# A change to a kernel

A Trainium2 kernel in Tile. Each change is traced through the code before it is run; then its result is given, and at the end why.

## The inputs

From the reference program:

~~~python
kernel_name = 'mk_adaln_d1_jaxref_r8_43ea11'
~~~

The reference program's inputs, by name, type and shape:

~~~text
L0_attn_x: float32 [4, 512, 256]
L0_attn_wq: float32 [256, 256]
L0_attn_wk: float32 [256, 64]
L0_attn_wv: float32 [256, 64]
L0_attn_wo: float32 [256, 256]
L0_ffn_gate_w: float32 [16, 256]
L0_ffn_expert_up_w: float32 [16, 352, 256]
L0_ffn_expert_down_w: float32 [16, 256, 176]
L0_ffn_shared_up_w: float32 [704, 256]
L0_ffn_shared_down_w: float32 [256, 352]
L0_c: float32 [4, 256]
L0_wmod: float32 [256, 1536]
~~~

## The kernel

This version passes the check below. Parts that the changes do not touch are left out, as marked.

~~~python
import math
from contextlib import ExitStack
import concourse.bass as bass
import concourse.tile as tile
from concourse import mybir
from concourse.bass import ts
from concourse.masks import make_identity
from concourse._compat import with_exitstack
F32 = mybir.dt.float32
BF16 = mybir.dt.bfloat16
AF = mybir.ActivationFunctionType
ALU = mybir.AluOpType
AX = mybir.AxisListType
PSUM = bass.MemoryType.PSUM
P = 128
B, S, D = 4, 512, 256
NT = S // P
KC = D // P
NG, REP, HD = 8, 4, 8
SLOTS = 2
NPK = NG // SLOTS
PH = SLOTS * REP
PT = 3
QK = PT * PT * HD
QKM = QK + PT
VW = HD + 1
E, I, TOPG, TOPK = 16, 176, 2, 4
NGRP = 4
EG = E // NGRP
SI = 2 * I
SCH = [(0, 128), (128, 128), (256, SI - 256)]
LEAD = 1.5
LN_EPS = 1e-5
CAP = B * S + P
NBLK = B * S * TOPK // P + E - 1
XW = D + 1 + E
HC = I // 2
NEG = -3.0e38
# ... lines 39 to 55 left out
):
    nc = tc.nc
    qk_scale = 1.0 / math.sqrt(HD)
    const = ctx.enter_context(tc.tile_pool(name="const", bufs=1))
    x_sb = const.tile([P, B * NT, D], F32, name="x_sb")
    x_r = x.rearrange("(n p) d -> p n d", p=P)
    out_r = out.rearrange("(n p) d -> p n d", p=P)
    nc.sync.dma_start(out=x_sb[:, 0:NT, :], in_=x_r[:, 0:NT, :])
    ident = const.tile([P, P], F32, name="ident")
    make_identity(nc, ident)
    ident_h = const.tile([P, P], BF16, name="ident_h")
    nc.gpsimd.tensor_copy(ident_h, ident)
    seen = const.tile([P, P], BF16, name="seen")
    nc.gpsimd.memset(seen, 0.0)
    nc.gpsimd.affine_select(
        out=seen,
        in_=seen,
# ... lines 73 to 78 left out
    mhalf = const.tile([P, NT], F32, name="mhalf")
    nc.gpsimd.memset(mhalf, -0.5)
    before = const.tile([P, E, E], F32, name="before")
    nc.gpsimd.memset(before, 1.0)
    nc.gpsimd.affine_select(
        out=before,
        in_=before,
# ... lines 86 to 91 left out
    sup_sb = const.tile([P, KC, 2 * SI], F32, name="sup_sb")
    sdown_sb = const.tile([P, len(SCH), D], F32, name="sdown_sb")
    gate_sb = const.tile([P, KC, E], F32, name="gate_sb")
    wo_sb = const.tile([P, KC, D], F32, name="wo_sb")
    mod_t = const.tile([P, KC, 2, B], F32, name="mod_t")
    g_sb = const.tile([P, B, 2, D], F32, name="g_sb")
    m2_sb = const.tile([P, B, 2, D], F32, name="m2_sb")
    h2t = const.tile([P, KC, B * S], F32, name="h2t")
    tri = const.tile([P, P], BF16, name="tri")
    nc.gpsimd.memset(tri, 1.0)
    nc.gpsimd.affine_select(
        out=tri,
        in_=tri,
# ... lines 105 to 110 left out
    ones = const.tile([P, P], BF16, name="ones")
    nc.gpsimd.memset(ones, 1.0)
    def steps_of(name, shape, pattern, base=0, channel=0):
        whole = const.tile(shape, mybir.dt.int32, name=f"{name}_i")
        nc.gpsimd.iota(whole, pattern=pattern, base=base, channel_multiplier=channel)
        t = const.tile(shape, F32, name=name)
        nc.gpsimd.tensor_copy(t, whole)
        return t
    tok = steps_of("tok", [P, B * NT], [[P, B * NT]], channel=1)
    place = steps_of("place", [P, TOPK, E], [[1, TOPK], [0, E]])
    tile_rows = steps_of("tile_rows", [P, B * NT], [[P, B * NT]])
    number = steps_of("number", [P, NBLK], [[1, NBLK]])
    expert = steps_of("expert", [P, E], [[1, E]])
    begin = steps_of("begin", [P, E], [[CAP, E]])
    free = const.tile([P, E], F32, name="free")
    nc.gpsimd.tensor_copy(free, begin)
    blank = const.tile([P, XW], F32, name="blank")
    nc.gpsimd.memset(blank, 0.0)
    nc.gpsimd.tensor_scalar(
        blank[:, D : D + 1], tok[:, 0:1], float(B * S), None, ALU.add
    )
    scratch = ctx.enter_context(
        tc.tile_pool(name="scratch", bufs=1, space=bass.MemoryType.DRAM)
    )
    rows_d = scratch.tile([E * CAP + P, XW], F32, name="rows_d")
    acc_d = [scratch.tile([B * S + P, D], F32, name=f"acc_d{n}") for n in range(2)]
    writes = []
    def write_rows(dma):
        tc.declare_no_dep(dma.ins, group="rows", reason="no two to one row")
        tc.add_to_no_dep_group("rows", dma.ins)
        writes.append(dma.ins)
    work = ctx.enter_context(tc.tile_pool(name="work", bufs=2))
    ps1 = ctx.enter_context(tc.tile_pool(name="ps1", bufs=1, space=PSUM))
    def attention():
        tail = []
        held = []
        with ExitStack() as ectx:
            wts = ectx.enter_context(tc.tile_pool(name="wts", bufs=1))
            wq_sb = wts.tile([P, KC, D], F32, name="wq_sb")
            wk_sb = wts.tile([P, KC, NG * HD], F32, name="wk_sb")
            wv_sb = wts.tile([P, KC, NG * HD], F32, name="wv_sb")
            vaugs = [wts.tile([P, NT, NG, 32], F32, name=f"vaug{n}") for n in range(2)]
            qx = [wts.tile([QKM, PH, S], BF16, name=f"qx{n}") for n in range(3)]
            kx = [wts.tile([QKM, SLOTS, S], BF16, name=f"kx{n}") for n in range(3)]
            ct = wts.tile([P, KC, B], F32, name="ct")
            nc.sync.dma_start(out=ct, in_=c_t.rearrange("(k p) b -> p k b", p=P))
            wmod_sb = wts.tile([P, KC, 6 * D], F32, name="wmod_sb")
            nc.sync.dma_start(out=wmod_sb, in_=wmod.rearrange("(k p) n -> p k n", p=P))
            nc.sync.dma_start(out=wq_sb, in_=wq.rearrange("(k p) n -> p k n", p=P))
            nc.sync.dma_start(out=wk_sb, in_=wk.rearrange("(k p) n -> p k n", p=P))
            nc.sync.dma_start(out=wv_sb, in_=wv.rearrange("(k p) n -> p k n", p=P))
            for t in vaugs:
                nc.gpsimd.memset(t, 0.0)
                for g in range(NG):
                    one = VW * (g % SLOTS) + HD
                    nc.gpsimd.memset(t[:, :, g, one : one + 1], 1.0)
            for t in kx:
                nc.gpsimd.memset(t, -1.0)
            sct = wts.tile([P, KC, B], F32, name="sct")
            nc.scalar.activation(sct, ct, AF.Silu)
            scb = wts.tile([P, KC, B, P], F32, name="scb")
            nc.vector.tensor_copy(scb, sct.unsqueeze(3).to_broadcast([P, KC, B, P]))
            pm = ps1.tile([P, KC, 2, B], F32, name="p1")
            for n in range(KC):
                for w in range(2):
# ... lines 176 to 185 left out
            def modulation(b):
                st = {}
                def project(parts):
                    st["p"] = ps1.tile([P, 2, D], F32, name="p1")
                    held.append(True)
                    for w, part in enumerate(parts):
                        for k in range(KC):
                            nc.tensor.matmul(
                                st["p"][:, w, :],
                                lhsT=scb[:, k, b, :],
                                rhs=wmod_sb[:, k, part * D : (part + 1) * D],
                                start=(k == 0),
                                stop=(k == KC - 1),
                            )
                def gates():
                    held.clear()
                    sign = work.tile([P, 2, D], F32, name="sign", bufs=1)
                    nc.vector.tensor_scalar(sign, st["p"], 0.0, 2.0, ALU.is_ge, ALU.mult)
                    nc.vector.tensor_scalar_add(sign, sign, -1.0)
                    mag = work.tile([P, 2, D], F32, name="mag", bufs=1)
                    nc.vector.tensor_tensor(mag, st["p"], sign, ALU.mult)
                    nc.vector.scalar_tensor_tensor(
                        g_sb[:, b], mag, 0.25, sign, ALU.max, ALU.mult
                    )
                def second():
                    project((3, 4))
                    held.clear()
                    nc.scalar.copy(m2_sb[:, b, 0, :], st["p"][:, 0, :])
                    nc.scalar.add(m2_sb[:, b, 1, :], st["p"][:, 1, :], 1.0)
                return [
                    lambda: project((2, 5)),
                    gates,
                    second,
                ]
            flow = ectx.enter_context(tc.tile_pool(name="flow", bufs=2))
            ps2 = ectx.enter_context(tc.tile_pool(name="ps2", bufs=2, space=PSUM))
            psr = ectx.enter_context(tc.tile_pool(name="psr", bufs=2, space=PSUM))
            psa = ectx.enter_context(tc.tile_pool(name="psa", bufs=1, space=PSUM))
            dram = ectx.enter_context(
                tc.tile_pool(name="dram", bufs=2 * NPK, space=bass.MemoryType.DRAM)
            )
            def layernorm(b):
                st = {}
                def stats():
                    s = work.tile([P, NT, 6], F32, name="bn")
                    mv = work.tile([P, NT, 2], F32, name="mv")
                    for i in range(NT):
                        nc.vector.bn_stats(s[:, i, :], x_sb[:, b * NT + i, :])
                        nc.vector.bn_aggr(mv[:, i, :], s[:, i, :])
                    ve = work.tile([P, NT], F32, name="ve")
                    nc.vector.tensor_scalar_add(ve, mv[:, :, 1], LN_EPS)
                    st.update(mv=mv, ve=ve)
                def root():
                    st["rs"] = work.tile([P, NT], F32, name="rs")
                    nc.gpsimd.tensor_tensor(st["rs"], st["ve"], mhalf, ALU.pow)
                def normalize():
                    xn = work.tile([P, NT, D], F32, name="xn", bufs=1)
                    for i in range(NT):
                        nc.vector.tensor_scalar(
                            xn[:, i, :],
                            x_sb[:, b * NT + i, :],
                            st["mv"][:, i, 0:1],
                            st["rs"][:, i : i + 1],
                            ALU.subtract,
                            ALU.mult,
                        )
                    st["xn"] = xn
                return [stats, root, normalize], st
            ht = {}
            def norm1(b):
                steps, st = layernorm(b)
                def turn(k):
                    if k == 0:
                        ht[b] = flow.tile([P, KC, S], F32, name="ht", bufs=1)
                    pt = ps1.tile([P, S], F32, name="p1")
# ... lines 261 to 275 left out
            def project_v(b):
                pv = ps1.tile([P, NT, NG * HD], F32, name="p1")
# ... lines 278 to 292 left out
            def split(project, n, dst):
                st = {}
                rows = n // len(dst)
                def high():
                    st["p"] = project()
                    held.append(True)
                    st["pt"] = flow.tile([P, PT, S], BF16, name="pt")
                    nc.scalar.copy(st["pt"][:n, 0, :], st["p"])
                def rest():
                    held.clear()
                    st["rest"] = flow.tile([P, S], F32, name="rest")
                    nc.vector.tensor_tensor(
                        st["rest"][:n], st["p"], st["pt"][:n, 0, :], ALU.subtract
                    )
                def mid():
                    nc.scalar.copy(st["pt"][:n, 1, :], st["rest"][:n])
                def low():
                    pt = st["pt"]
                    nc.vector.tensor_tensor(
                        pt[:n, 2, :], st["rest"][:n], pt[:n, 1, :], ALU.subtract
                    )
                    for i, t in enumerate(dst):
                        nc.sync.dma_start(
                            out=t.rearrange("a p t -> p a t"), in_=pt[i * rows : (i + 1) * rows]
                        )
                return high, rest, mid, low
            def project_qk(b):
                def project(w, n):
                    p = ps1.tile([P, S], F32, name="p1")[:n]
                    for k in range(KC):
                        nc.tensor.matmul(
                            p,
                            lhsT=w[:, k, :],
                            rhs=ht[b][:, k, :],
                            start=(k == 0),
                            stop=(k == KC - 1),
                        )
                    return p
                def packs(out, s0, n, rows):
                    name = "qd" if out is qd else "kd"
                    dst = [dram.tile([PT, HD * rows, S], BF16, name=name) for _ in range(n)]
                    for i, t in enumerate(dst):
                        out[s0 + i] = t
                    return dst
                n = NPK // KC
                q0, q1 = [
                    split(
                        lambda m=m: project(wq_sb[:, :, ts(m, P)], P),
                        P,
                        packs(qd, NPK * b + n * m, n, PH),
                    )
                    for m in range(KC)
                ]
                k0 = split(
                    lambda: project(wk_sb, NG * HD), NG * HD, packs(kd, NPK * b, NPK, SLOTS)
                )
                return [
# ... lines 350 to 354 left out
            def both(xs, ys):
                def run(x, y):
                    x()
                    y()
                return [lambda x=x, y=y: run(x, y) for x, y in zip(xs, ys)]
            def load(s):
                q = qd[s].rearrange("a (d h) t -> (a d) h t", d=HD)
                for b in range(PT):
                    k = kd[s][b].rearrange("(d g) t -> d g t", d=HD)
                    nc.sync.dma_start(out=qx[s % 3][ts(b, PT * HD)], in_=q)
                    for a in range(PT):
                        nc.sync.dma_start(out=kx[s % 3][ts(PT * b + a, HD)], in_=k)
            def row_max(s, j, i, r, n):
                w = (i + 1) * P
                pr = psr.tile([P, S], F32, name="pr")[:, : n * w].rearrange(
                    "p (n w) -> p n w", n=n
                )
                for h in range(n):
                    nc.tensor.matmul(
                        pr[:, h, :],
                        lhsT=qx[s % 3][:QK, REP * j + r + h, ts(i, P)],
                        rhs=kx[s % 3][:QK, j, :w],
                        start=True,
                        stop=False,
                        skip_group_check=True,
                    )
                nc.tensor.matmul(
                    pr[:, :, w - P :],
                    lhsT=ident_h,
                    rhs=seen.unsqueeze(1).to_broadcast([P, n, P]),
                    start=False,
                    stop=True,
                    skip_group_check=True,
                )
                if s not in mx:
                    mx[s] = flow.tile([P, NT, PH], F32, name="mx_s")
                c0 = REP * j + r
                nc.vector.tensor_reduce(mx[s][:, i, c0 : c0 + n], pr, AX.X, ALU.max)
            def maxes(s):
                return [
                    (j, i, r, n)
                    for j in range(SLOTS)
                    for i in range(NT)
                    for n in (max(1, NT // (i + 1)),)
                    for r in range(0, REP, n)
                ]
            def shift(s):
                rows = PT * PH
                parts = flow.tile([P, NT, PT, PH], BF16, name="mparts")
                def split_max():
                    m = mx[s]
                    for a in range(PT):
                        nc.vector.tensor_copy(parts[:, :, a, :], m)
                        if a < PT - 1:
                            nc.vector.tensor_tensor(m, m, parts[:, :, a, :], ALU.subtract)
                def place():
                    pm = ps1.tile([P, S], F32, name="p1")
                    for i in range(NT):
                        nc.tensor.matmul(
                            pm[:rows, ts(i, P)],
                            lhsT=parts[:, i].rearrange("p a h -> p (a h)"),
                            rhs=ident_h,
                            start=True,
                            stop=True,
                        )
                    mrow = flow.tile([rows, S], BF16, name="mrow")
                    nc.scalar.copy(mrow, pm[:rows])
                    nc.sync.dma_start(out=qx[s % 3][QK:QKM], in_=mrow)
                return [split_max, place]
            def scores(s, j, c):
                w = S - c * P
                n = min(REP, 2 * S // w)
                exs = [None] * REP
                def step(r):
                    pe = ps2.tile([P, 2 * S], F32, name="p2")
                    room = S if w > S // 2 else w
                    pe = pe[:, : n * room].rearrange("p (n w) -> p n w", n=n)[:, :, :w]
                    for h in range(n):
                        nc.tensor.matmul(
                            pe[:, h, :],
                            lhsT=kx[s % 3][:, j, ts(c, P)],
                            rhs=qx[s % 3][:, REP * j + r + h, c * P :],
                            start=True,
                            stop=True,
                        )
                    ex = flow.tile([P, 2 * S], F32, name="ex", bufs=5)
                    ex = ex[:, : n * w].rearrange("p (n w) -> p n w", n=n)
                    nc.scalar.activation(ex, pe, AF.Exp, scale=qk_scale)
                    nc.gpsimd.affine_select(
                        out=ex[:, :, 0:P],
                        in_=ex[:, :, 0:P],
                        pattern=[[0, n], [1, P]],
                        base=0,
                        channel_multiplier=-1,
                        compare_op=ALU.is_ge,
                        fill=0.0,
                    )
                    for h in range(n):
                        exs[r + h] = ex[:, h, :]
                return [lambda r=r: step(r) for r in range(0, REP, n)], exs
            def weigh(s, j, c, exs, pa):
                b, n = divmod(s, NPK)
                w = S - c * P
                for r in range(REP):
                    nc.tensor.matmul(
                        pa[32 * r : 32 * r + 32, c * P :],
                        lhsT=vaugs[b % 2][:, c, SLOTS * n + j, :],
                        rhs=exs[r],
                        start=(j == 0 and c == 0),
                        stop=(j == SLOTS - 1 and c == NT - 1),
                        skip_group_check=True,
                    )
            def finish(s, pa):
                b, n = divmod(s, NPK)
                m = SLOTS
                st = {}
                def evacuate():
                    yr = work.tile([P, S], F32, name="yr", bufs=1)
                    nc.scalar.copy(yr, pa)
                    st["yr"] = yr
                def divide():
                    pt = ps1.tile([P, NT, P], F32, name="p1")
                    for i in range(NT):
                        nc.tensor.transpose(pt[:, i, :], st["yr"][:, ts(i, P)], ident)
                    pv = pt.rearrange("p i (r d) -> p i r d", d=32)[:, :, :, 0 : m * VW]
                    pv = pv.rearrange("p i r (j d) -> p i r j d", d=VW)
                    rc = work.tile([P, NT, REP, m], F32, name="rc")
                    nc.vector.reciprocal(rc, pv[:, :, :, :, HD])
                    if n == 0:
                        ys[b] = work.tile([P, NT, D], F32, name="y")
                    c0 = n * REP * SLOTS * HD
                    yv = ys[b][:, :, c0 : c0 + REP * m * HD]
                    yv = yv.rearrange("p i (r j d) -> p i r j d", r=REP, d=HD)
                    for i in range(NT):
                        nc.vector.tensor_tensor(
                            yv[:, i],
                            pv[:, i, :, :, 0:HD],
                            rc[:, i].unsqueeze(3).to_broadcast([P, REP, m, HD]),
                            ALU.mult,
                        )
                return evacuate, divide
            def after(b):
                st = {}
                def turn(k):
                    if k == 0:
                        st["yt"] = work.tile([P, KC, S], F32, name="yt", bufs=1)
                    pt = ps1.tile([P, S], F32, name="p1")
                    for i in range(NT):
                        nc.tensor.transpose(pt[:, ts(i, P)], ys[b][:, i, ts(k, P)], ident)
                    nc.scalar.copy(st["yt"][:, k, :], pt)
                def project(half):
                    po = ps1.tile([P, 2, D], F32, name="p1")
                    for j in range(2):
                        for k in range(KC):
                            nc.tensor.matmul(
                                po[:, j, :],
                                lhsT=st["yt"][:, k, ts(2 * half + j, P)],
                                rhs=wo_sb[:, k, :],
                                start=(k == 0),
                                stop=(k == KC - 1),
                            )
                    ao = work.tile([P, 2, D], F32, name="ao")
                    nc.vector.tensor_tensor(
                        ao, po, g_sb[:, b, 0:1, :].to_broadcast([P, 2, D]), ALU.mult
                    )
                    st[half] = ao
                def add(half):
                    xs = x_sb[:, b * NT + 2 * half : b * NT + 2 * half + 2, :]
                    nc.gpsimd.tensor_tensor(xs, xs, st[half], ALU.add)
                return [
                    *[lambda k=k: turn(k) for k in range(KC)],
                    *[lambda h=h, f=f: f(h) for h in range(NT // 2) for f in (project, add)],
                    *norm2(b),
                ]
            def rank(vals, n, m, tag, rk=None):
                vi = vals.unsqueeze(3).to_broadcast([P, n, m, m])
                vj = vals.unsqueeze(2).to_broadcast([P, n, m, m])
                gt = work.tile([P, n, m, m], F32, name=f"gt{tag}", bufs=1)
                nc.vector.tensor_tensor(gt, vj, vi, ALU.is_gt)
                eq = work.tile([P, n, m, m], F32, name=f"eq{tag}", bufs=1)
                nc.vector.tensor_tensor(eq, vj, vi, ALU.is_equal)
                nc.vector.tensor_tensor(
                    eq, eq, before[:, 0:m, 0:m].unsqueeze(1).to_broadcast([P, n, m, m]), ALU.mult
                )
                nc.vector.tensor_tensor(gt, gt, eq, ALU.add)
                if rk is None:
                    rk = work.tile([P, n, m], F32, name=f"rk{tag}")
                nc.vector.tensor_reduce(rk, gt, AX.X, ALU.add)
                return rk
            def norm2(b):
                steps, ln = layernorm(b)
                st = {}
                def modulate(i):
                    if i == 0:
                        st["row"] = work.tile([P, NT, XW], F32, name="row", bufs=1)
                    h = st["row"][:, i, 0:D]
                    nc.gpsimd.tensor_tensor(h, ln["xn"][:, i, :], m2_sb[:, b, 1, :], ALU.mult)
                    nc.gpsimd.tensor_tensor(h, h, m2_sb[:, b, 0, :], ALU.add)
                def turn(k):
                    pt = ps1.tile([P, S], F32, name="p1")
                    for i in range(NT):
                        nc.tensor.transpose(pt[:, ts(i, P)], st["row"][:, i, ts(k, P)], ident)
                    nc.scalar.copy(h2t[:, k, ts(b, S)], pt)
                def logits():
                    st["pl"] = ps1.tile([P, NT, E], F32, name="p1")
                    held.append(True)
                    for i in range(NT):
                        for k in range(KC):
                            nc.tensor.matmul(
                                st["pl"][:, i, :],
                                lhsT=h2t[:, k, b * S + i * P : b * S + (i + 1) * P],
                                rhs=gate_sb[:, k, :],
                                start=(k == 0),
                                stop=(k == KC - 1),
                            )
                def less_max():
                    held.clear()
                    mx = work.tile([P, NT], F32, name="mx")
                    nc.vector.tensor_reduce(mx, st["pl"], AX.X, ALU.max)
                    st["sc"] = work.tile([P, NT, E], F32, name="sc")
                    nc.vector.tensor_tensor(
                        st["sc"], st["pl"], mx.unsqueeze(2).to_broadcast([P, NT, E]), ALU.subtract
                    )
                def exps():
                    nc.scalar.activation(st["sc"], st["sc"], AF.Exp)
                def softmax():
                    sc = st["sc"]
                    sm = work.tile([P, NT], F32, name="sm")
                    nc.vector.tensor_reduce(sm, sc, AX.X, ALU.add)
                    nc.vector.reciprocal(sm, sm)
                    nc.vector.tensor_tensor(
                        sc, sc, sm.unsqueeze(2).to_broadcast([P, NT, E]), ALU.mult
                    )
                def groups():
                    sc = st["sc"].rearrange("p i (g e) -> p (i g) e", e=EG)
                    gs = work.tile([P, NT, NGRP], F32, name="gs")
                    nc.vector.tensor_reduce(gs.rearrange("p i g -> p (i g)"), sc, AX.X, ALU.max)
                    rk = rank(gs, NT, NGRP, "g")
                    nc.vector.tensor_scalar(rk, rk, float(TOPG), None, ALU.is_lt)
                    nc.vector.tensor_tensor(
                        sc,
                        sc,
                        rk.rearrange("p i g -> p (i g)")
                        .unsqueeze(2)
                        .to_broadcast([P, NT * NGRP, EG]),
                        ALU.mult,
                    )
                    st["rk"] = work.tile([P, NT, E], F32, name="rk")
                    st["cw"] = work.tile([P, NT, E], F32, name="cw")
                def experts(i):
                    sc = st["sc"][:, i : i + 1, :]
                    rk = st["rk"][:, i : i + 1, :]
                    rank(sc, 1, E, "e", rk)
                    nc.vector.scalar_tensor_tensor(
                        st["cw"][:, i : i + 1, :], rk, float(TOPK), sc, ALU.is_lt, ALU.mult
                    )
                def weights():
                    cw = st["cw"]
                    sm = work.tile([P, NT], F32, name="sm")
                    nc.vector.tensor_reduce(sm, cw, AX.X, ALU.add)
                    nc.vector.tensor_scalar_add(sm, sm, 1e-20)
                    nc.vector.reciprocal(sm, sm)
                    nc.vector.tensor_tensor(
                        st["row"][:, :, D + 1 :],
                        cw,
                        sm.unsqueeze(2).to_broadcast([P, NT, E]),
                        ALU.mult,
                    )
                    nc.vector.tensor_copy(
                        st["row"][:, :, D : D + 1], tok[:, ts(b, NT)].unsqueeze(2)
                    )
                    st["sel"] = work.tile([P, NT, E], BF16, name="sel")
                    nc.vector.tensor_scalar(st["sel"], st["rk"], float(TOPK), None, ALU.is_lt)
                def count():
                    st["pc"] = ps1.tile([P, NT + 1, E], F32, name="p1")
                    held.append(True)
                    for i in range(NT + 1):
                        for j in range(min(i + 1, NT)):
                            nc.tensor.matmul(
                                st["pc"][:, i, :],
                                lhsT=tri if i == j else ones,
                                rhs=st["sel"][:, j, :],
                                start=(j == 0),
                                stop=(j == min(i, NT - 1)),
                            )
                def slots():
                    held.clear()
                    pc = st["pc"]
                    at = work.tile([P, NT, E], F32, name="at")
                    nc.vector.tensor_tensor(
                        at, pc[:, 0:NT, :], free.unsqueeze(1).to_broadcast([P, NT, E]), ALU.add
                    )
                    nc.vector.tensor_tensor(free, free, pc[:, NT, :], ALU.add)
                    st["slot"] = work.tile([P, NT, TOPK], mybir.dt.uint32, name="slot")
                    slot = work.tile([P, NT, TOPK], F32, name="slot_f")
                    for i in range(NT):
                        is_kth = work.tile([P, TOPK, E], F32, name="is_kth")
                        nc.vector.tensor_tensor(
                            is_kth,
                            st["rk"][:, i : i + 1, :].to_broadcast([P, TOPK, E]),
                            place,
                            ALU.is_equal,
                        )
                        nc.vector.tensor_tensor(
                            is_kth,
                            is_kth,
                            at[:, i : i + 1, :].to_broadcast([P, TOPK, E]),
                            ALU.mult,
                        )
                        nc.vector.tensor_reduce(slot[:, i, :], is_kth, AX.X, ALU.add)
                    nc.vector.tensor_copy(st["slot"], slot)
                def scatter(i):
                    for k in range(TOPK):
                        write_rows(
                            nc.gpsimd.indirect_dma_start(
                                out=rows_d,
                                out_offset=bass.IndirectOffsetOnAxis(
                                    ap=st["slot"][:, i, k : k + 1], axis=0
                                ),
                                in_=st["row"][:, i, :],
                                in_offset=None,
                            )
                        )
                return [
                    *steps,
                    *[lambda i=i: modulate(i) for i in range(NT)],
                    *[lambda k=k: turn(k) for k in range(KC)],
                    logits,
                    less_max,
                    exps,
                    softmax,
                    groups,
                    *[lambda i=i: experts(i) for i in range(NT)],
                    weights,
                    count,
                    slots,
                    *[lambda i=i: scatter(i) for i in range(NT)],
                ]
            for step in norm1(0):
# ... lines 694 to 696 left out
            for b in range(1, B):
                nc.sync.dma_start(
                    out=x_sb[:, b * NT : (b + 1) * NT, :], in_=x_r[:, b * NT : (b + 1) * NT, :]
                )
            nc.sync.dma_start(out=gate_sb, in_=gate_t.rearrange("(k p) n -> p k n", p=P))
            nc.sync.dma_start(out=sup_sb, in_=sup_t.rearrange("(k p) n -> p k n", p=P))
            for n, (r0, rows) in enumerate(SCH):
                nc.sync.dma_start(out=sdown_sb[:rows, n, :], in_=sdown_t[r0 : r0 + rows, :])
            nc.sync.dma_start(out=wo_sb, in_=wo.rearrange("(k p) n -> p k n", p=P))
            ns = B * NPK
            units = [(s, m) for s in range(ns) for m in maxes(s)]
            cols = sum((m[1] + 1) * m[3] for m in maxes(0))
            given = 0
            def row_maxes(upto):
                nonlocal given
                done = []
                while units and given < upto * cols:
                    s, m = units.pop(0)
                    row_max(s, *m)
                    given += (m[1] + 1) * m[3]
                    if not units or units[0][0] != s:
                        done += shift(s)
                return done
            for t in acc_d:
                nc.sync.dma_start(
                    out=t.rearrange("(n p) d -> p n d", p=P),
                    in_=blank[:, 0:D].unsqueeze(1).to_broadcast([P, B * NT + 1, D]),
                )
            write_rows(nc.sync.dma_start(out=rows_d[E * CAP :, :], in_=blank))
            soon = []
            pend = []
            def next_step(queue):
                if queue:
                    queue.pop(0)()
            for step in row_maxes(1):
                step()
            soon += row_maxes(LEAD)
            for s in range(ns):
                b, n = divmod(s, NPK)
                if n == 0 and b + 1 < B:
                    pend += norm1(b + 1)
                if n == 2:
                    assert b == B - 1 or (b + 1) * NPK in kd
                    pend += after(b - 1) if b > 0 else sum(map(modulation, range(B)), [])
                if s + 2 < ns:
                    load(s + 2)
                pa = psa.tile([P, S], F32, name="pa")
                steps = [(j, c) for j in range(SLOTS) for c in range(NT)]
                total = 2 * sum(NT - c for _, c in steps)
                gone = 0
                last = None
                for t, (j, c) in enumerate(steps):
                    parts, exs = scores(s, j, c)
                    for k, part in enumerate(parts):
                        part()
                        gone += (NT - c) / len(parts)
                        soon += row_maxes(s + LEAD + gone / total)
                        if k > 0:
                            next_step(pend)
                    if last is not None:
                        weigh(s, *last, pa)
                        gone += NT - last[1]
                    soon += row_maxes(s + LEAD + gone / total)
                    last = (j, c, exs)
                    for queue in (pend, soon) if held else (soon, pend):
                        next_step(queue)
                weigh(s, *last, pa)
                evacuate, divide = finish(s, pa)
                evacuate()
                soon.append(divide)
            tail += soon + pend + after(B - 1)
        return tail
    def ffn(tail):
        bctx = ExitStack()
        wp = bctx.enter_context(tc.tile_pool(name="ffn_w", bufs=1))
        up_sb = wp.tile([P, E, KC, 2 * I], F32, name="up_sb")
        down_sb = wp.tile([HC, E, 2, D], F32, name="down_sb")
        for e in range(0, E, NGRP):
            nc.sync.dma_start(out=up_sb[:, e : e + NGRP], in_=up_t[:, e : e + NGRP])
            nc.sync.dma_start(out=down_sb[:, e : e + NGRP], in_=down_t[:, e : e + NGRP])
        def shared(b):
            hidden = []
            def up(n):
                r0, rows = SCH[n]
                pg = psf.tile([P, S], F32, name="pf")
                pu = psf.tile([P, S], F32, name="pf")
                for t, c0 in ((pg, r0), (pu, SI + r0)):
                    for k in range(KC):
                        nc.tensor.matmul(
                            t[:rows, :],
                            lhsT=sup_sb[:, k, c0 : c0 + rows],
                            rhs=h2t[:, k, ts(b, S)],
                            start=(k == 0),
                            stop=(k == KC - 1),
                        )
                sg = hp.tile([P, S], F32, name="sg", bufs=1)
                nc.scalar.activation(sg[:rows, :], pg[:rows, :], AF.Silu)
                a = hp.tile([P, S], F32, name="a", bufs=len(SCH) + 1)
                nc.vector.tensor_tensor(a[:rows, :], sg[:rows, :], pu[:rows, :], ALU.mult)
                hidden.append((a, rows))
            def down(i):
                po = pso.tile([P, D], F32, name="po")
                for n, (a, rows) in enumerate(hidden):
                    nc.tensor.matmul(
                        po,
                        lhsT=a[:rows, ts(i, P)],
                        rhs=sdown_sb[:rows, n, :],
                        start=(n == 0),
                        stop=(n == len(SCH) - 1),
                    )
                o = hp.tile([P, D], F32, name="o")
                nc.vector.tensor_tensor(o, po, g_sb[:, b, 1, :], ALU.mult)
                xs = x_sb[:, b * NT + i, :]
                nc.gpsimd.tensor_tensor(xs, xs, o, ALU.add)
            return [
                *[lambda n=n: up(n) for n in range(len(SCH))],
                *[lambda i=i: down(i) for i in range(NT)],
            ]
        with tc.tile_pool(name="psf", bufs=4, space=PSUM) as psf, tc.tile_pool(
            name="pso", bufs=2, space=PSUM
        ) as pso, tc.tile_pool(name="shared", bufs=2) as hp:
            units = sum(map(shared, range(B - 1)), [])
            for n, step in enumerate(tail):
                step()
                if units and n % 2:
                    units.pop(0)()
            for unit in units + shared(B - 1):
                unit()
        fp = bctx.enter_context(tc.tile_pool(name="ffn", bufs=2))
        def less(name, shape, a, b, op):
            t = fp.tile(shape, F32, name=name, bufs=1)
            nc.vector.tensor_tensor(t, a, b, op)
            return t
        def total(name, shape, a):
            t = fp.tile(shape, F32, name=name, bufs=1)
            nc.vector.tensor_reduce(t, a, AX.X, ALU.add)
            return t
        def whole(name, t):
            n = fp.tile(list(t.shape), mybir.dt.int32, name=name, bufs=1)
            nc.vector.tensor_copy(n, t)
            return n
        ends = whole("ends", free)
        rows = less("rows", [P, E], free, begin, ALU.subtract)
        full = less(
# ... lines 841 to 850 left out
        first = total("first", [P, E], earlier)
# ... lines 852 to 859 left out
        of = total("of", [P, NBLK], gone)
        is_of = fp.tile([P, NBLK, E], F32, name="is_of", bufs=1)
# ... lines 862 to 878 left out
        SP, PE = mybir.EngineType.SP, mybir.EngineType.PE
        def read(t, n, engine, top):
            return nc.values_load(
                t[0:1, n : n + 1],
                engines=[engine],
                min_val=0,
                max_val=top,
                skip_runtime_bounds_check_because="counted and clamped above",
            )
# ... lines 888 to 890 left out
        pst = bctx.enter_context(tc.tile_pool(name="pst", bufs=2, space=PSUM))
        psu = bctx.enter_context(tc.tile_pool(name="psu", bufs=2, space=PSUM))
        psb = bctx.enter_context(tc.tile_pool(name="psb", bufs=1, space=PSUM))
        psy = bctx.enter_context(tc.tile_pool(name="psy", bufs=2, space=PSUM))
        st = {}
        def fetch(j):
            r = read(row_i, j, SP, E * CAP)
            x = fp.tile([P, XW], F32, name="x", bufs=4)
            dma = nc.sync.dma_start(out=x, in_=rows_d[bass.ds(r, P), :])
            if j == 0:
                data = mybir.DependencyInfo(
                    mybir.DependencyClass.Sync, mybir.DependencyReason.DATA
                )
                for w in writes:
                    tc.add_manual_dep(dma.ins, w.name, data, reason="rows")
            st[j] = {"x": x}
        def turn(j):
            x = st[j]["x"]
            pt = pst.tile([P, KC, P], F32, name="pt2")
            for k in range(KC):
                nc.tensor.transpose(pt[:, k, :], x[:, ts(k, P)], ident)
            xt = fp.tile([P, KC, P], F32, name="xt")
            nc.scalar.copy(xt, pt)
            token = fp.tile([P, 1], mybir.dt.uint32, name="token", bufs=4)
            nc.vector.tensor_copy(token, x[:, D : D + 1])
            cw = fp.tile([P, 1], F32, name="cw_b", bufs=4)
            junk = fp.tile([P, E], F32, name="junk")
# ... lines 918 to 921 left out
        def up(j):
            e = read(of_i, j, PE, E - 1)
            pu = psu.tile([P, 2 * I], F32, name="pu")
# ... lines 925 to 932 left out
            sg = fp.tile([P, I], F32, name="sg_b")
            nc.scalar.activation(sg, pu[:, 0:I], AF.Silu)
            a = fp.tile([P, I], F32, name="a_b")
            nc.vector.tensor_tensor(a, sg, pu[:, I:], ALU.mult)
            st[j].update(a=a, e=e)
        def turn_back(j):
            pt = psb.tile([HC, 2, P], F32, name="pb")
            for c in range(2):
                nc.tensor.transpose(pt[:, c, :], st[j]["a"][:, ts(c, HC)], ident)
            at = fp.tile([HC, 2, P], F32, name="at_b")
            nc.vector.tensor_copy(at, pt)
            st[j]["at"] = at
        def down(j):
            e = st[j]["e"]
            py = psy.tile([P, D], F32, name="py")
# ... lines 948 to 955 left out
            y = fp.tile([P, D], F32, name="y_b", bufs=3)
# ... lines 957 to 979 left out
        ep = ctx.enter_context(tc.tile_pool(name="end", bufs=1))
        half = NT // 2
        sums = []
        for n in range(B * NT // half):
            pair = [ep.tile([P, half, D], F32, name=f"s{n}_{i}") for i in range(2)]
# ... lines 985 to 997 left out
    ET = mybir.EngineType
# ... lines 999 to 1013 left out
):
# ... lines 1015 to 1038 left out
    for name, a in laid.items():
        a = np.ascontiguousarray(a)
        arrays[f"in_{name}"] = a
        args.append(
            nc.dram_tensor(
# ... lines 1044 to 1046 left out
    args.append(nc.dram_tensor("out_0", (B * S, D), F32, kind="ExternalOutput").ap())
# ... lines 1048 to 1052 left out
~~~

## The check

Each version is built for the chip and then run in the instruction-level simulator with its race detector on. The run must end, and the outputs must be finite and agree with the reference within bounds. A version can fail by a data race, a semaphore race, a deadlock, NaN or inf, wrong values, a read of memory that it has not written, or a refusal by the build. The simulator fills memory that was never written with NaN and refuses most reads of bytes that still belong to an earlier tile. Tile gives a tile its slot at its first write; tiles of one tag take their slots in the order in which the code first writes them, while other ready work may be reordered; a deadlock over slots is found when the kernel is built.

## Change 1, to the kernel above

~~~diff
--- before.py
+++ after.py
@@ -21,8 +21,7 @@
 NPK = NG // SLOTS
 PH = SLOTS * REP
 PT = 3
-QK = PT * PT * HD
-QKM = QK + PT
+QKZ = P - PT
 VW = HD + 1
 E, I, TOPG, TOPK = 16, 176, 2, 4
 NGRP = 4
@@ -117,7 +116,6 @@
         nc.gpsimd.tensor_copy(t, whole)
         return t
     tok = steps_of("tok", [P, B * NT], [[P, B * NT]], channel=1)
-    place = steps_of("place", [P, TOPK, E], [[1, TOPK], [0, E]])
     tile_rows = steps_of("tile_rows", [P, B * NT], [[P, B * NT]])
     number = steps_of("number", [P, NBLK], [[1, NBLK]])
     expert = steps_of("expert", [P, E], [[1, E]])
@@ -150,8 +148,8 @@
             wk_sb = wts.tile([P, KC, NG * HD], F32, name="wk_sb")
             wv_sb = wts.tile([P, KC, NG * HD], F32, name="wv_sb")
             vaugs = [wts.tile([P, NT, NG, 32], F32, name=f"vaug{n}") for n in range(2)]
-            qx = [wts.tile([QKM, PH, S], BF16, name=f"qx{n}") for n in range(3)]
-            kx = [wts.tile([QKM, SLOTS, S], BF16, name=f"kx{n}") for n in range(3)]
+            qx = [wts.tile([P, PH, S], BF16, name=f"qx{n}") for n in range(3)]
+            kx = [wts.tile([P, SLOTS, S], BF16, name=f"kx{n}") for n in range(3)]
             ct = wts.tile([P, KC, B], F32, name="ct")
             nc.sync.dma_start(out=ct, in_=c_t.rearrange("(k p) b -> p k b", p=P))
             wmod_sb = wts.tile([P, KC, 6 * D], F32, name="wmod_sb")
@@ -166,6 +164,8 @@
                     nc.gpsimd.memset(t[:, :, g, one : one + 1], 1.0)
             for t in kx:
                 nc.gpsimd.memset(t, -1.0)
+            for t in qx:
+                nc.gpsimd.memset(t, 0.0)
             sct = wts.tile([P, KC, B], F32, name="sct")
             nc.scalar.activation(sct, ct, AF.Silu)
             scb = wts.tile([P, KC, B, P], F32, name="scb")
@@ -372,8 +372,8 @@
                 for h in range(n):
                     nc.tensor.matmul(
                         pr[:, h, :],
-                        lhsT=qx[s % 3][:QK, REP * j + r + h, ts(i, P)],
-                        rhs=kx[s % 3][:QK, j, :w],
+                        lhsT=qx[s % 3][:QKZ, REP * j + r + h, ts(i, P)],
+                        rhs=kx[s % 3][:QKZ, j, :w],
                         start=True,
                         stop=False,
                         skip_group_check=True,
@@ -419,7 +419,7 @@
                         )
                     mrow = flow.tile([rows, S], BF16, name="mrow")
                     nc.scalar.copy(mrow, pm[:rows])
-                    nc.sync.dma_start(out=qx[s % 3][QK:QKM], in_=mrow)
+                    nc.sync.dma_start(out=qx[s % 3][QKZ:], in_=mrow)
                 return [split_max, place]
             def scores(s, j, c):
                 w = S - c * P
@@ -599,17 +599,22 @@
                         .to_broadcast([P, NT * NGRP, EG]),
                         ALU.mult,
                     )
-                    st["rk"] = work.tile([P, NT, E], F32, name="rk")
-                    st["cw"] = work.tile([P, NT, E], F32, name="cw")
-                def experts(i):
-                    sc = st["sc"][:, i : i + 1, :]
-                    rk = st["rk"][:, i : i + 1, :]
-                    rank(sc, 1, E, "e", rk)
-                    nc.vector.scalar_tensor_tensor(
-                        st["cw"][:, i : i + 1, :], rk, float(TOPK), sc, ALU.is_lt, ALU.mult
-                    )
+                def largest():
+                    st["top"] = work.tile([P, NT, 8], F32, name="top")
+                    for i in range(NT):
+                        nc.vector.max(st["top"][:, i, :], st["sc"][:, i, :])
+                    nc.vector.memset(st["top"][:, :, TOPK:], -1.0)
+                def experts():
+                    left = work.tile([P, NT, E], F32, name="left")
+                    for i in range(NT):
+                        nc.vector.match_replace(
+                            left[:, i, :], st["top"][:, i, :], st["sc"][:, i, :], -2.0
+                        )
+                    st["sel"] = work.tile([P, NT, E], BF16, name="sel")
+                    nc.vector.tensor_scalar(st["sel"], left, 0.0, None, ALU.is_lt)
                 def weights():
-                    cw = st["cw"]
+                    cw = work.tile([P, NT, E], F32, name="cw")
+                    nc.vector.tensor_tensor(cw, st["sc"], st["sel"], ALU.mult)
                     sm = work.tile([P, NT], F32, name="sm")
                     nc.vector.tensor_reduce(sm, cw, AX.X, ALU.add)
                     nc.vector.tensor_scalar_add(sm, sm, 1e-20)
@@ -623,8 +628,6 @@
                     nc.vector.tensor_copy(
                         st["row"][:, :, D : D + 1], tok[:, ts(b, NT)].unsqueeze(2)
                     )
-                    st["sel"] = work.tile([P, NT, E], BF16, name="sel")
-                    nc.vector.tensor_scalar(st["sel"], st["rk"], float(TOPK), None, ALU.is_lt)
                 def count():
                     st["pc"] = ps1.tile([P, NT + 1, E], F32, name="p1")
                     held.append(True)
@@ -641,28 +644,21 @@
                     held.clear()
                     pc = st["pc"]
                     at = work.tile([P, NT, E], F32, name="at")
-                    nc.vector.tensor_tensor(
-                        at, pc[:, 0:NT, :], free.unsqueeze(1).to_broadcast([P, NT, E]), ALU.add
+                    nc.vector.scalar_tensor_tensor(
+                        at,
+                        pc[:, 0:NT, :],
+                        1.0,
+                        free.unsqueeze(1).to_broadcast([P, NT, E]),
+                        ALU.add,
+                        ALU.add,
                     )
                     nc.vector.tensor_tensor(free, free, pc[:, NT, :], ALU.add)
+                    nc.vector.tensor_tensor(at, at, st["sel"], ALU.mult)
+                    four = work.tile([P, NT, 8], F32, name="four")
+                    for i in range(NT):
+                        nc.vector.max(four[:, i, :], at[:, i, :])
                     st["slot"] = work.tile([P, NT, TOPK], mybir.dt.uint32, name="slot")
-                    slot = work.tile([P, NT, TOPK], F32, name="slot_f")
-                    for i in range(NT):
-                        is_kth = work.tile([P, TOPK, E], F32, name="is_kth")
-                        nc.vector.tensor_tensor(
-                            is_kth,
-                            st["rk"][:, i : i + 1, :].to_broadcast([P, TOPK, E]),
-                            place,
-                            ALU.is_equal,
-                        )
-                        nc.vector.tensor_tensor(
-                            is_kth,
-                            is_kth,
-                            at[:, i : i + 1, :].to_broadcast([P, TOPK, E]),
-                            ALU.mult,
-                        )
-                        nc.vector.tensor_reduce(slot[:, i, :], is_kth, AX.X, ALU.add)
-                    nc.vector.tensor_copy(st["slot"], slot)
+                    nc.vector.tensor_scalar_add(st["slot"], four[:, :, 0:TOPK], -1.0)
                 def scatter(i):
                     for k in range(TOPK):
                         write_rows(
@@ -684,7 +680,8 @@
                     exps,
                     softmax,
                     groups,
-                    *[lambda i=i: experts(i) for i in range(NT)],
+                    largest,
+                    experts,
                     weights,
                     count,
                     slots,
@@ -764,7 +761,8 @@
                 evacuate, divide = finish(s, pa)
                 evacuate()
                 soon.append(divide)
-            tail += soon + pend + after(B - 1)
+            first = [pend.pop(0)] if held else []
+            tail += first + soon + pend + after(B - 1)
         return tail
     def ffn(tail):
         bctx = ExitStack()
~~~

### Trace

1. The diff in order.
   - Constants: `QK`=72 and `QKM`=75 go; `QKZ`=125 arrives.
   - `place` [P,4,16] in `const` goes.
   - `qx`, `kx` grow from 75 to 128 partitions; a GpSimd memset of 0.0 fills each `qx`.
   - `row_max` contracts over `:QKZ`; `mrow` lands in `qx[s % 3][QKZ:]`.
   - `rank` for experts is replaced by `max`, `memset`, `match_replace` on tags `top`, `left`; `sel` moves to `experts`, `cw` to `weights`.
   - `slots` uses `four` and a shift of one; `slot_f`, `is_kth` go.
   - Four step entries become `largest, experts`.
   - The tail may begin with `pend.pop(0)` when `held`.

2. Row ranges of `qx` and `kx`. `load` writes `qx` through `ts(b, PT * HD)` for b=0,1,2: rows 0–23, 24–47, 48–71. It writes `kx` through `ts(PT * b + a, HD)`: first rows 0–7, middle 32–39, last 64–71. Rows 72–124 of `qx` hold the new 0.0, and those of `kx` hold -1.0. Each product there is a finite zero, so `row_max` over 125 rows gives the old sum. `mrow` has PT*PH=24 rows of S and fills 3 partitions (125, 126, 127) by 8 by 512: the same 24*512 elements in the same order as before. `scores` over 128 rows adds -1 times the three maximum parts. The value is unchanged.

3. Can reuse disturb the padding? s=0 and s=3 share `qx[0]`. Loads touch 0–71 and `mrow` touches 125–127, so nothing rewrites 72–124. The memset precedes the first loads in code order if the calls sit in the left-out lines 694 to 696; the printed loop loads from s+2=2, well after. Tile orders the overlapping write after the memset. The DMA's start partition 125 is not a compute operand's, while every compute operand here starts at 0.

4. Space and matmul legality. Per partition, `qx` is 8*512*2=8192 bytes and `kx` 2048 bytes, as before, because the allocator reserves those bytes on all partitions. `gte`, `eqe`, `is_kth`, `slot_f` and `place` outweigh `top`, `left` and `four`. 128 rows fit the array. No PSUM shape changes.

5. Does `largest` find the right four? After `groups`, `sc` is the softmax value in two of four groups, eight experts, and 0 in the others. `max` takes [P,16] and gives eight descending values in `top[:, i, :]`. The memset then sets entries 4–7 to -1.0; it overlaps `max`'s output, so Tile orders it. In `match_replace`, those -1.0 entries meet only scores ≥ 0 and match nothing. The four leading values match fp32 bits copied from the same tile and become -2.0, so `left` has four negatives for i=0, and likewise for i=3. Tied values are listed once per occurrence, and each entry takes one occurrence, so four are still selected. The Trainium skill, in the page VectorE: DVE Perf Modes, names the match load and replace as an instruction pair on this engine; its operands are all SBUF from partition 0.

6. `sel` and `weights`. `is_lt` 0.0 writes 1 or 0, exact in BF16. `cw` = `sc`*`sel` mixes fp32 and bf16 inputs, which VectorE converts to fp32 internally. The result equals the old rank mask times score. `sel` is written in `experts` before `weights`, `count` and `slots` read it; no printed reader of `st["rk"]` or `st["cw"]` remains. The local `rk` in `groups` is still supplied by `rank`.

7. Slot numbers. `at` = `pc` + 1 + `free`, with just one PSUM input, `pc`. Could expert 0's first slot be lost? Its base is 0, so the first token gives 0+1=1, above the zeros left by `at * sel`. The last expert begins at 15*2176=32640; values stay below 34817, exact in fp32. Each row has four positive entries, and `max` puts them in `four[:, i, 0:4]`. Subtracting 1.0 restores the integers and writes uint32. Their k order is now by slot, but `scatter` writes the same `row` to every slot, so order carries no meaning. Unselected zeros lie in entries 4–7 and are never turned into offsets. `free` is read by `at` before its update, a write-after-read that Tile tracks.

8. Does the shortened step list strand the single `p1` slot? A scores pass has part counts 2,2,1,1 for c=0..3: four extra `pend` steps plus eight ordinary ones, 12 per s. `after(2)` enters at s=14, giving 24 steps through s=15 if the queue was empty. The list is 2 turns, 4 project/add, 3 stats, 4 modulates, 2 turns =15; logits 16, less_max 17, exps 18, softmax 19, groups 20, largest 21, experts 22, weights 23, count 24. So the loop can end with `pc` held and `slots` next. `divide` in `soon` also takes `p1`; placed ahead of `slots` it would wait on a slot whose release comes later. The new line pops `slots` first: `first + soon + pend`. The reader of `pc` precedes `divide`, and that suspicion closes.

9. Is `pend[0]` always the consumer when `held`? `high`, `logits`, `count` and `project` are all `pend` steps; `soon` holds `split_max`, `place` and `divide`, none of which sets `held`. Count is followed directly by slots, logits by less_max, project by gates.
   - At s=7 the same arithmetic can leave count last. At s=8, norm1(3) is appended behind, and the k=1 step calls `slots` before any `soon` step.
   - Within the loop, `(pend, soon) if held` releases first.
   - How `both` pairs the qk steps is in the left-out lines 350 to 354, which the diff does not touch.

10. The assertion at n==2 needs `kd` for the next batch. Two fewer `pend` steps in `after(0)` bring the projections of `norm1(3)` earlier, and `load(s + 2)` follows it. Tail steps run after the attention pools close, but `slots`, `divide` and `scatter` use `ps1`, `work` and `const`, all opened on `ctx`. `scatter` remains after `slots`, and its DMAs stay in `writes`, which `fetch(0)` depends on. Rows written stay distinct, because slots are unique per expert.

11. Weighing. No fault was found in the printed lines. The riskiest new access is the last `count`'s `p1` tile held while `divide` queues for the same slot; `first = [pend.pop(0)] if held else []` closes it. Padding is covered by `nc.gpsimd.memset(t, 0.0)`, and slot zero by the added 1.0. Residual doubt lies in the hidden qk pairing under a shifted schedule. The forecast is that the outputs agree with the reference.

Verdict before the run: it passes the check (chance of passing: 87 in 100).

### Result

The version passed the check.

## Why change 1 passed

A near version deadlocked:

~~~text
DeadlockException: Deadlock detected!
Tile p1_5190 (needed by I-5191, InstMatmult from kernel.py::478) is waiting for a slot of tag 'p1' (without tag= or offset=, a tile's tag is its name) of pool 'ps1' (bufs=1); all of that tag's slots are held by p1_5141.
If the tiles on a line above must be live at the same time, raise bufs= for their tag or give some of them another tag.
  line 1045, in kernel: with tile.TileContext(nc) as tc:
~~~

From that version to this one:

~~~diff
--- before.py
+++ after.py
@@ -762,5 +762,6 @@
                 evacuate()
                 soon.append(divide)
-            tail += soon + pend + after(B - 1)
+            first = [pend.pop(0)] if held else []
+            tail += first + soon + pend + after(B - 1)
         return tail
     def ffn(tail):
~~~

The easiest place to break is the single `ps1` slot of tag `p1` where the attention loop hands over to the tail. Each `s` runs 12 `pend` steps: 8 ordinary ones and 4 from `if k > 0`. `after(2)` enters at `s`=14, so 24 of its steps run. With `largest, experts` in place of four `experts(i)`, the 24th is `count`. It takes a `p1` tile and sets `held`; its reader `slots` is next. After that, `soon.append(divide)` queues a step that also needs `p1`.

In the near version `soon + pend` put `divide` before `slots`. The message shows that shape: a matmul's `p1_5190` waits while the only slot is held by `p1_5141`. Counted from the hunk headers, `kernel.py::478` is the `nc.tensor.transpose` in `divide`, so `p1_5190` is its `pt`. The message does not name the holder's step; by the step count it is the `pc` tile. The message and the stated slot order fit this rule: with `bufs=1`, where an engine issues its instructions in the order written, the earlier tile's last reader on that engine must be placed before its work on the later tile.

`first = [pend.pop(0)] if held else []` moves `slots` ahead of `divide`. Before change 1 the 24th step was the last `experts(i)`; `weights`, `count` and `slots` then followed one another in the tail, with at most `shared` units between them, which take no `p1` tile, so nothing was held at the boundary.

On a chip. No chip run of this version is shown, and a pass in the simulator leaves that open.

The trace in hindsight. The forecast was right. Step 8 decided it: its counts, 12 steps per `s`, 24 through `s`=15 and `count` as number 24, all recount correctly, and it named `divide` as the step that would block. The pass settles the padding, top-four and slot-shift doubts as far as the simulator's values reach. Step 3 left the placing of the first `qx` loads to left-out lines, and step 9 left the pairing made by `both` there too; the passing build shows no deadlock from it.

To carry over. When a change alters the number of steps in an interleaved queue, recount which step is last before each hand-over, and check that no single-buffer PSUM tile is still unread when another queue's step takes the same tag.
